# A change to a kernel

A Trainium2 kernel in raw Bass. Each change is traced through the code before it is run; then its result is given, and at the end why.

## The inputs

From the reference program:

~~~python
kernel_name = 'mk_cond_resid_d2_seqx_r4_3ade89'
~~~

The reference program's inputs, by name, type and shape:

~~~text
x: float32 [128, 64, 1024]
cond_128: float32 [128, 128]
fside_S_0: float32 [64]
L0_cond_weight: float32 [64, 16, 9]
L0_cond_c_weight: float32 [64, 128]
L1_cond_W0: float32 [128, 128]
L1_cond_b0: float32 [128]
L1_cond_W1: float32 [128, 128]
L1_cond_b1: float32 [128]
L1_cond_W2: float32 [128, 8]
L1_cond_b2: float32 [8]
L1_cond_weight: float32 [8, 64, 64, 1]
L1_cond_bias_k: float32 [8, 64]
~~~

## The kernel

This version passes the check below.

~~~python
from contextlib import ExitStack
import numpy as np
import concourse.bass as bass
from concourse import mybir
F32 = mybir.dt.float32
F32R = mybir.dt.float32r
I32 = mybir.dt.int32
ALU = mybir.AluOpType
ACT = mybir.ActivationFunctionType
AX = mybir.AxisListType
P = 128
NS, C, L = 128, 64, 1024
G, TAPS, PAD = 4, 9, 4
CG = C // G
KQ = 4
PH = 8
NJ = L // PH
JB = NJ // 32
CC = CG // KQ
SG = 2 * G
S = 4
NB = NS // S
PR = S // 2
NP = NS // 2
KE = 8
D = 128
XW = PAD + PR * L
TJ = NJ + 1
BANK = 512
def build(nc, x, cond_t, cw_t, fside, conv_w, w0, b0, w1, b1, w2, b2, mix_w, bias_k, consts, edge_bits, out):
    ctx = ExitStack()
    with ctx:
        def sb(name, shape, dt=F32):
            return ctx.enter_context(nc.sbuf_tensor(name, shape, dt))
        def ps(name, shape):
            return ctx.enter_context(nc.psum_tensor(name, shape, F32))
        def sem(name):
            return ctx.enter_context(nc.semaphore(name))
        xin = [sb(f"xin{i}", [P, XW]) for i in range(2)]
        xcol = sb("xcol", [P, PR * JB, PH, CC * SG])
        xph = [sb(f"xph{i}", [P, S, G, TJ]) for i in range(2)]
        xhi = [sb(f"xhi{i}", [P, S, G, TJ], F32R) for i in range(2)]
        xlo = [sb(f"xlo{i}", [P, S, G, TJ], F32R) for i in range(2)]
        ycol = sb("ycol", [P, PR * JB, PH * CC, 2, G])
        yz = sb("yz", [P, 4, PR, L])
        ynat = [yz[:, i] for i in range(2)]
        zout = [yz[:, 2 + i] for i in range(2)]
        mixw = yz[0:KE].rearrange("e a r l -> e (a r l)").rearrange("e (o p) -> e o p", p=P)
        mixt = sb("mixt", [P, CG, G, NS])
        mixv = [sb(f"mixv{i}", [P, PR, P]) for i in range(2)]
        wraw = sb("wraw", [P, 2, G, P])
        whi = sb("whi", [P, 2, G, P], F32R)
        wlo = sb("wlo", [P, 2, G, P], F32R)
        CW = 2 * P + P + C + 2
        cst = sb("cst", [P, CW])
        condt = sb("condt", [P, NS])
        cwt = sb("cwt", [P, P])
        w0s, w1s, w2s = sb("w0s", [P, D]), sb("w1s", [P, D]), sb("w2s", [P, KE])
        cols = sb("cols", [P, 3])
        b2s = sb("b2s", [1, KE])
        bks = sb("bks", [KE, P])
        ones = sb("ones", [1, P])
        ebits = sb("ebits", [P, 2], I32)
        h1, h2 = sb("h1", [P, NS]), sb("h2", [P, NS])
        negmax, esum, erec = sb("negmax", [P, 1]), sb("esum", [P, 1]), sb("erec", [P, 1])
        expv, att, attt = sb("expv", [P, KE]), sb("att", [P, KE]), sb("attt", [KE, NS])
        full = sb("full", [P, 2, NS])
        half = sb("half", [P, 2, NP])
        beta = sb("beta", [P, 2, NP])
        gam = [sb(f"gam{i}", [P, PR]) for i in range(2)]
        at = 0
        residual = cst[:, at:at + 2 * P].rearrange("p (b c) -> p b c", b=2); at += 2 * P
        ident = cst[:, at:at + P]; at += P
        same = cst[:, at:at + C]; at += C
        smask = cst[:, at:at + 2];
        yps = [ps(f"yps{g}", [P, 2, PR * NJ]) for g in range(G)]
        zps = ps("zps", [P, L])
        gps = ps("gps", [P, BANK])
        sps = ps("sps", [P, BANK])
        x_in = [sem(f"x_in{i}") for i in range(2)]
        z_out = [sem(f"z_out{i}") for i in range(2)]
        p_in, pm_in, pw_in = sem("p_in"), sem("pm_in"), sem("pw_in")
        wrapped = sem("wrapped")
        cols_made = sem("cols_made")
        turned = sem("turned")
        edged = sem("edged")
        hi_made = sem("hi_made")
        lo_made = sem("lo_made")
        conv_done = sem("conv_done")
        ycol_made = sem("ycol_made")
        ynat_made = sem("ynat_made")
        mixv_made = sem("mixv_made")
        gam_mm = sem("gam_mm")
        gam_made = sem("gam_made")
        mix_done = sem("mix_done")
        z_made = sem("z_made")
        zeroed = sem("zeroed")
        w_sum, w_hi, w_lo = sem("w_sum"), sem("w_hi"), sem("w_lo")
        mm, gelu, sm, b_act, b_dve, agg_mm, agg_out = (sem(n) for n in (
            "mm", "gelu", "sm", "b_act", "b_dve", "agg_mm", "agg_out"))
        def x_rows(t, pair):
            return t.rearrange("(n s) (g c) l -> n c (s g) l", s=2, g=G)[bass.ds(pair, 1)].rearrange(
                "n c q l -> (n c) q l")
        block = ctx.enter_context(nc.Block())
        @block.sync
        def _(sp):
            def load(n, slot):
                if not (isinstance(n, int) and n < 2):
                    sp.wait_ge(cols_made, n - 1)
                for r in range(PR):
                    sp.dma_start(xin[slot][:, PAD + r * L:PAD + r * L + L], x_rows(x, 2 * n + r)).then_inc(x_in[slot], 16)
            def store(n, slot):
                for r in range(PR):
                    sp.wait_ge(z_made, 2 * n + r + 1)
                    sp.dma_start(x_rows(out, 2 * n + r), zout[slot][:, r]).then_inc(z_out[slot], 16)
            sp.dma_start(wraw[:], conv_w).then_inc(pw_in, 16)
            sp.dma_start(cst[:], consts).then_inc(pw_in, 16)
            sp.dma_start(ebits[:], edge_bits).then_inc(pw_in, 16)
            load(0, 0)
            load(1, 1)
            load(2, 0)
            load(3, 1)
            with sp.Fori(0, NB // 2 - 2) as i:
                for c in range(2):
                    load(2 * i + c + 4, c)
                    store(2 * i + c, c)
            for n in range(NB - 4, NB):
                store(n, n % 2)
            for slot in range(2):
                sp.wait_ge(z_out[slot], 32 * (NB // 2))
        @block.gpsimd
        def _(pool):
            nc.gpsimd.memset(ones[:], 1.0).then_inc(zeroed, 1)
            pool.wait_ge(w_hi, 1)
            nc.gpsimd.tensor_tensor(wlo[:], wraw[:], whi[:].bitcast(F32), ALU.subtract).then_inc(w_lo, 1)
            def low(n, slot):
                for h in range(2):
                    pool.wait_ge(hi_made, 2 * n + h + 1)
                    g = slice(2 * h, 2 * h + 2)
                    nc.gpsimd.tensor_tensor(xlo[slot][:, :, g], xph[slot][:, :, g], xhi[slot][:, :, g].bitcast(F32),
                                            ALU.subtract).then_inc(lo_made, 1)
            def matrices(n, slot):
                if not (isinstance(n, int) and n < 2):
                    pool.wait_ge(mix_done, 2 * n - 2)
                for r in range(PR):
                    nc.gpsimd.tensor_tensor(
                        mixv[slot][:, r].rearrange("p (c s g) -> p c s g", c=CG, s=2),
                        mixt[:, :, :, bass.ds(4 * n + 2 * r, 2)].rearrange("p c g s -> p c s g"),
                        smask.unsqueeze(1).unsqueeze(3).broadcast_to([P, CG, 2, G]),
                        ALU.mult).then_inc(mixv_made, 1)
            low(0, 0)
            low(1, 1)
            pool.wait_ge(agg_out, C // 4)
            matrices(0, 0)
            low(2, 0)
            matrices(1, 1)
            low(3, 1)
            matrices(2, 0)
            low(4, 0)
            with pool.Fori(1, NB // 2 - 2) as i:
                for c in range(2):
                    matrices(2 * i + c + 1, 1 - c)
                    low(2 * i + c + 3, 1 - c)
            matrices(NB - 3, 1)
            low(NB - 1, 1)
            matrices(NB - 2, 0)
            matrices(NB - 1, 1)
        @block.scalar
        def _(act):
            for k, (dst, src) in enumerate((
                    (condt, cond_t), (w0s, w0), (w1s, w1), (w2s, w2), (cwt, cw_t))):
                act.dma_start(dst[:], src).then_inc(p_in, 16)
            for k, src in enumerate((b0, b1, fside)):
                act.dma_start(cols[:, k:k + 1], src).then_inc(p_in, 16)
            act.dma_start(b2s[:], b2).then_inc(p_in, 16)
            act.dma_start(bks[:], bias_k).then_inc(pm_in, 16)
            act.dma_start(mixw, mix_w).then_inc(pm_in, 16)
            def wrap(n, slot):
                act.wait_ge(x_in[slot], 32 * (n // 2 + 1) if isinstance(n, int) else 16 * n + 32 - 16 * slot)
                nc.scalar.activation(xin[slot][:, 0:PAD], xin[slot][:, PR * L:], ACT.Copy).then_inc(wrapped, 1)
            def high(n, slot):
                act.wait_ge(edged, 3 * n + 3)
                for h in range(2):
                    if not (isinstance(n, int) and n < 2):
                        act.wait_ge(conv_done, 4 * n - 6 + 2 * h)
                    g = slice(2 * h, 2 * h + 2)
                    nc.scalar.activation(xhi[slot][:, :, g], xph[slot][:, :, g], ACT.Copy).then_inc(hi_made, 1)
            def evacuate(n, slot):
                for r in range(PR):
                    act.wait_ge(gam_mm, 2 * n + r + 1)
                    nc.scalar.activation(gam[slot][:, r:r + 1], gps[:, 2 * slot + r:2 * slot + r + 1], ACT.Identity,
                                         bias=beta[:, 1, bass.ds(2 * n + r, 1)]).then_inc(gam_made, 1)
                    act.wait_ge(gam_made, 2 * n + r + 1)
                    act.wait_ge(mix_done, 2 * n + r + 1)
                    if r == 0 and not (isinstance(n, int) and n < 2):
                        act.wait_ge(z_out[slot], 32 * (n // 2) if isinstance(n, int) else 16 * n - 16 * slot)
                    nc.scalar.activation(
                        zout[slot][:, r].rearrange("p (b j q) -> p b q j", b=JB, q=PH),
                        zps[:].rearrange("p (b q j) -> p b q j", b=JB, q=PH), ACT.Identity,
                        bias=gam[slot][:, r:r + 1]).then_inc(z_made, 1)
            def around(n, slot):
                wrap(n + 4, slot)
                evacuate(n, slot)
                high(n + 3, 1 - slot)
            act.wait_ge(w_sum, 1)
            nc.scalar.activation(whi[:], wraw[:], ACT.Copy).then_inc(w_hi, 1)
            wrap(0, 0)
            wrap(1, 1)
            act.wait_ge(p_in, 16 * 9)
            act.wait_ge(mm, 1)
            nc.scalar.activation(h1[:], sps[:, 0:NS], ACT.Gelu, bias=cols[:, 0:1]).then_inc(gelu, 1)
            act.wait_ge(mm, 2)
            nc.scalar.activation(h2[:], sps[:, NS:2 * NS], ACT.Gelu, bias=cols[:, 1:2]).then_inc(gelu, 1)
            act.wait_ge(sm, 1)
            nc.scalar.activation(expv[:], sps[:, 2 * NS:2 * NS + KE], ACT.Exp, bias=negmax[:],
                                 accum_out=esum[:]).then_inc(gelu, 1)
            act.wait_ge(mm, 4)
            nc.scalar.activation(attt[:], sps[0:KE, 3 * NS:4 * NS], ACT.Copy).then_inc(gelu, 1)
            nc.scalar.activation(full[:, 0], gps[:, 0:NS], ACT.Identity, bias=cols[:, 2:3]).then_inc(b_act, 1)
            act.wait_ge(mm, 5)
            nc.scalar.activation(full[:, 1], gps[:, NS:2 * NS], ACT.Copy).then_inc(b_act, 1)
            high(0, 0)
            high(1, 1)
            wrap(2, 0)
            high(2, 0)
            wrap(3, 1)
            act.wait_ge(b_dve, 4)
            for n in range(2):
                around(n, n)
            with act.Fori(1, NB // 2 - 2) as i:
                for c in range(2):
                    around(2 * i + c, c)
            evacuate(NB - 4, 0)
            high(NB - 1, 1)
            for n in range(NB - 3, NB):
                evacuate(n, n % 2)
        @block.vector
        def _(dve):
            def columns(n, slot):
                dve.wait_ge(wrapped, n + 1)
                if not (isinstance(n, int) and n < 1):
                    dve.wait_ge(turned, 2 * n)
                nc.vector.transpose(
                    xcol[:].rearrange("q b p c -> q (b p c)"),
                    xin[slot][:, 0:PR * L].rearrange("q (b j p) -> q b p j", j=32, p=PH)).then_inc(cols_made, 1)
            def phases(n, slot, r):
                if r == 0:
                    dve.wait_ge(cols_made, n + 1)
                    if not (isinstance(n, int) and n < 2):
                        dve.wait_ge(lo_made, 2 * n - 2)
                nc.vector.transpose(
                    xph[slot][:, 2 * r:2 * r + 2, :, 0:NJ].rearrange("q s g (b j) -> q b (s g) j", j=32),
                    xcol[:, JB * r:JB * r + JB].rearrange("q b p (c h) -> q b h (p c)", c=CC)).then_inc(turned, 1)
            def edges(n, slot):
                v = xph[slot][:].bitcast(I32).rearrange("q (r s) g j -> q r (s g) j", r=PR)
                dve.wait_ge(turned, 2 * n + 2)
                for r in range(PR):
                    nc.vector.tensor_scalar(v[:, r, :, NJ], v[:, (r + 1) % PR, :, 0], ebits[:, 0:1], None,
                                            ALU.bitwise_and).then_inc(edged, 1)
                dve.wait_ge(edged, 3 * n + 2)
                nc.vector.tensor_scalar(v[:, :, :, 0], v[:, :, :, 0], ebits[:, 1:2], None,
                                        ALU.bitwise_and).then_inc(edged, 1)
            def y_columns(n, g):
                dve.wait_ge(conv_done, 4 * n + g + 1)
                if g == 0 and not (isinstance(n, int) and n < 1):
                    dve.wait_ge(ynat_made, n)
                nc.vector.transpose(ycol[:, :, :, :, g].rearrange("q b c s -> q s b c"),
                                    yps[g][:].rearrange("q s (b j) -> q s b j", j=32)).then_inc(ycol_made, 1)
            def y_natural(n, slot):
                dve.wait_ge(ycol_made, 4 * n + 4)
                if not (isinstance(n, int) and n < 2):
                    dve.wait_ge(mix_done, 2 * n - 2)
                nc.vector.transpose(ynat[slot].rearrange("q r c -> q (r c)"),
                                    ycol[:].rearrange("q b c s g -> q (b c s g)")).then_inc(ynat_made, 1)
            def ahead(n, slot):
                columns(n, slot)
                phases(n, slot, 0)
                phases(n, slot, 1)
                edges(n, slot)
            dve.wait_ge(pw_in, 48)
            nc.vector.tensor_tensor(wraw[:], wraw[:], residual.unsqueeze(2).broadcast_to([P, 2, G, P]),
                                    ALU.add).then_inc(w_sum, 1)
            ahead(0, 0)
            dve.wait_ge(mm, 3)
            nc.vector.tensor_reduce(negmax[:], sps[:, 2 * NS:2 * NS + KE], AX.X, ALU.max, negate=True).then_inc(sm, 1)
            dve.wait_ge(gelu, 3)
            nc.vector.reciprocal(erec[:], esum[:]).then_inc(sm, 1)
            dve.wait_ge(sm, 2)
            nc.vector.tensor_scalar(att[:], expv[:], erec[:], None, ALU.mult).then_inc(sm, 1)
            dve.wait_ge(b_act, 2)
            for k in range(2):
                nc.vector.tensor_scalar(half[:, k], full[:, k, 0::2], smask[:, 0:1], None, ALU.mult).then_inc(b_dve, 1)
            for k in range(2):
                dve.wait_ge(b_dve, 1 + k)
                nc.vector.scalar_tensor_tensor(out=beta[:, k], in0=full[:, k, 1::2], scalar=smask[:, 1:2],
                                               in1=half[:, k], op0=ALU.mult, op1=ALU.add).then_inc(b_dve, 1)
            for a in range(C // 4):
                dve.wait_ge(agg_mm, a + 1)
                nc.vector.tensor_tensor(
                    mixt[:].rearrange("p c g b -> p (c g) b")[:, 4 * a:4 * a + 4],
                    yps[a % G][:].rearrange("p s (o b) -> p (s o) b", b=NS),
                    same[:, 4 * a:4 * a + 4].unsqueeze(2).broadcast_to([P, 4, NS]), ALU.add).then_inc(agg_out, 1)
            ahead(1, 1)
            ahead(2, 0)
            def step(n, slot, more=True):
                y_columns(n, 0)
                if more:
                    columns(n + 3, 1 - slot)
                y_columns(n, 1)
                if more:
                    phases(n + 3, 1 - slot, 0)
                y_columns(n, 2)
                if more:
                    phases(n + 3, 1 - slot, 1)
                y_columns(n, 3)
                if more:
                    edges(n + 3, 1 - slot)
                y_natural(n, slot)
            for n in range(2):
                step(n, n)
            with dve.Fori(1, NB // 2 - 2) as i:
                for c in range(2):
                    step(2 * i + c, c)
            step(NB - 4, 0)
            for n in range(NB - 3, NB):
                step(n, n % 2, more=False)
        @block.tensor
        def _(pe):
            pe.wait_ge(p_in, 16 * 9)
            nc.tensor.matmul(sps[:, 0:NS], w0s[:], condt[:], start=True, stop=True).then_inc(mm, 1)
            nc.tensor.matmul(gps[:, 0:NS], cwt[:], condt[:], start=True, stop=True)
            pe.wait_ge(gelu, 1)
            nc.tensor.matmul(sps[:, NS:2 * NS], w1s[:], h1[:], start=True, stop=True).then_inc(mm, 1)
            pe.wait_ge(gelu, 2)
            pe.wait_ge(zeroed, 1)
            nc.tensor.matmul(sps[:, 2 * NS:2 * NS + KE], h2[:], w2s[:], start=True, stop=False)
            nc.tensor.matmul(sps[:, 2 * NS:2 * NS + KE], ones[:], b2s[:], start=False, stop=True).then_inc(mm, 1)
            pe.wait_ge(sm, 3)
            pe.wait_ge(pw_in, 48)
            nc.tensor.matmul(sps[0:KE, 3 * NS:4 * NS], att[:], ident, start=True, stop=True).then_inc(mm, 1)
            pe.wait_ge(gelu, 4)
            pe.wait_ge(pm_in, 32)
            pe.wait_ge(b_act, 1)
            nc.tensor.matmul(gps[:, NS:2 * NS], bks[:], attt[:], start=True, stop=True).then_inc(mm, 1)
            for a in range(C // 4):
                if a >= G:
                    pe.wait_ge(agg_out, a - G + 1)
                for o in range(4):
                    last = nc.tensor.matmul(
                        yps[a % G][:, o // 2, o % 2 * NS:o % 2 * NS + NS], mixw[:, 4 * a + o], attt[:],
                        start=True, stop=True)
                last.then_inc(agg_mm, 1)
            pe.wait_ge(w_lo, 1)
            pe.wait_ge(agg_out, C // 4)
            def conv(n, slot, g):
                if g % 2 == 0:
                    pe.wait_ge(lo_made, 2 * n + g // 2 + 1)
                if not (isinstance(n, int) and n < 1):
                    pe.wait_ge(ycol_made, 4 * n - 3 + g)
                parts = [(wlo, xhi), (whi, xlo), (whi, xhi)]
                for i, (w, v) in enumerate(parts):
                    for b in range(2):
                        last = nc.tensor.matmul(yps[g][:].rearrange("p s (r j) -> p s r j", r=PR), w[:, b, g],
                                                v[slot][:, :, g, b:b + NJ].rearrange("p (r s) j -> p s r j", r=PR),
                                                start=i + b == 0, stop=i == 2 and b == 1)
                last.then_inc(conv_done, 1)
            def mix(n, slot, r):
                if r == 0:
                    pe.wait_ge(ynat_made, n + 1)
                pe.wait_ge(mixv_made, 2 * n + r + 1)
                if isinstance(n, int) and n + r < 1:
                    pe.wait_ge(b_act, 2)
                else:
                    pe.wait_ge(gam_made, 2 * n + r)
                nc.tensor.matmul(gps[:, 2 * slot + r:2 * slot + r + 1], mixv[slot][:, r], beta[:, 0, bass.ds(2 * n + r, 1)],
                                 start=True, stop=True).then_inc(gam_mm, 1)
                if not (isinstance(n, int) and n < 1 and r == 0):
                    pe.wait_ge(z_made, 2 * n + r)
                for h in range(2):
                    cut = slice(BANK * h, BANK * h + BANK)
                    last = nc.tensor.matmul(zps[:, cut], mixv[slot][:, r], ynat[slot][:, r, cut], start=True, stop=True)
                last.then_inc(mix_done, 1)
            def both(n, slot):
                conv(n, slot, 0)
                mix(n - 1, 1 - slot, 0)
                conv(n, slot, 1)
                conv(n, slot, 2)
                mix(n - 1, 1 - slot, 1)
                conv(n, slot, 3)
            for g in range(G):
                conv(0, 0, g)
            pe.wait_ge(b_dve, 4)
            both(1, 1)
            both(2, 0)
            with pe.Fori(1, NB // 2 - 1) as i:
                both(2 * i + 1, 1)
                both(2 * i + 2, 0)
            both(NB - 1, 1)
            mix(NB - 1, 1, 0)
            mix(NB - 1, 1, 1)
def constants():
    k, r = np.arange(P) // 32, np.arange(P) % 32
    phase, cc = r // CC, r % CC
    alike = (k[:, None] == k) & (cc[:, None] == cc)
    gap = phase[:, None] - phase
    residual = [alike & (gap == TAPS // 2), alike & (gap + PH == TAPS // 2)]
    c, s, g = np.arange(P) // SG, np.arange(P) // G % 2, np.arange(P) % G
    o = np.arange(C)
    same = (c[:, None] == o // G) & (g[:, None] == o % G)
    smask = s[:, None] == np.arange(2)
    ebits = -np.stack([phase < PAD, phase >= PAD], 1).astype(np.int32)
    return np.concatenate([*residual, np.eye(P) > 0, same, smask], 1).astype(np.float32), ebits
def rows(v):
    v = v.reshape(-1, G, CG).transpose(0, 2, 1)[:, :, None, :]
    return np.broadcast_to(v, (v.shape[0], CG, 2, G)).reshape(-1, P)
def conv_places(w):
    w = w.reshape(G, KQ, CC, KQ, CC, TAPS).transpose(3, 4, 0, 1, 2, 5)
    at = np.zeros((KQ, PH, CC, 2, G, KQ, PH, CC), w.dtype)
    for b in range(2):
        for p in range(PH):
            for q in range(PH):
                if 0 <= p - q + PH * b < TAPS:
                    at[:, p, :, b, :, :, q, :] = w[..., p - q + PH * b]
    return at.reshape(P, 2, G, P)
def kernel(**inputs):
    import concourse.bacc as bacc
    from concourse.bass_utils import run_bass_kernel_spmd
    a = {n: np.asarray(v) for n, v in inputs.items()}
    mix_w = a["L1_cond_weight"].reshape(KE, G, CG, C).transpose(0, 2, 1, 3).reshape(KE * C, C)
    consts, ebits = constants()
    arrays = {
        "x": a["x"], "cond_t": a["cond_128"].T, "cw_t": rows(a["L0_cond_c_weight"].T),
        "fside": rows(a["fside_S_0"]).T, "conv_w": conv_places(a["L0_cond_weight"]),
        "w0": a["L1_cond_W0"], "b0": a["L1_cond_b0"][:, None], "w1": a["L1_cond_W1"], "b1": a["L1_cond_b1"][:, None],
        "w2": a["L1_cond_W2"], "b2": a["L1_cond_b2"][None], "mix_w": rows(mix_w).reshape(KE, C, P),
        "bias_k": rows(a["L1_cond_bias_k"]), "consts": consts, "ebits": ebits,
    }
    arrays = {f"in_{n}": np.ascontiguousarray(v) for n, v in arrays.items()}
    nc = bacc.Bacc("TRN2", target_bir_lowering=False, num_devices=1)
    args = [nc.dram_tensor(n, v.shape, mybir.dt.from_np(v.dtype), kind="ExternalInput").ap() for n, v in arrays.items()]
    args.append(nc.dram_tensor("out", (NS, C, L), F32, kind="ExternalOutput").ap())
    build(nc, *args)
    r = run_bass_kernel_spmd(nc, [arrays], core_ids=[0])
    return r.results[0]["out"]
~~~

## The check

Each version is built for the chip and then run in the instruction-level simulator with its race detector on. The run must end, and the outputs must be finite and agree with the reference within bounds. A version can fail by a data race, a semaphore race, a deadlock, NaN or inf, wrong values, a read of memory that it has not written, or a refusal by the build. The simulator fills memory that was never written with NaN and refuses most reads of bytes that still belong to an earlier tile.

## Change 1, to the kernel above

~~~diff
--- before.py
+++ after.py
@@ -27,7 +27,15 @@
 XW = PAD + PR * L
 TJ = NJ + 1
 BANK = 512
-def build(nc, x, cond_t, cw_t, fside, conv_w, w0, b0, w1, b1, w2, b2, mix_w, bias_k, consts, edge_bits, out):
+AO = BANK // NP
+EX = 2 * KE + 1
+MLP_PARTS = {"condt": NS, "w0": D, "w1": D, "w2": KE, "b0": 1, "b1": 1, "fside": 1,
+             "smask": 2,
+             "parity": 2,
+             "pairs": NP,
+             "ones": P, "b2": KE}
+MLP_COLS = sum(MLP_PARTS.values())
+def build(nc, x, conv_w, mlp, cond_w, mix_w, edge_bits, out):
     ctx = ExitStack()
     with ctx:
         def sb(name, shape, dt=F32):
@@ -42,44 +50,37 @@
         xhi = [sb(f"xhi{i}", [P, S, G, TJ], F32R) for i in range(2)]
         xlo = [sb(f"xlo{i}", [P, S, G, TJ], F32R) for i in range(2)]
         ycol = sb("ycol", [P, PR * JB, PH * CC, 2, G])
-        yz = sb("yz", [P, 4, PR, L])
-        ynat = [yz[:, i] for i in range(2)]
-        zout = [yz[:, 2 + i] for i in range(2)]
-        mixw = yz[0:KE].rearrange("e a r l -> e (a r l)").rearrange("e (o p) -> e o p", p=P)
-        mixt = sb("mixt", [P, CG, G, NS])
+        ynat = [sb(f"ynat{i}", [P, PR, L]) for i in range(2)]
+        zout = [sb(f"zout{i}", [P, PR, L]) for i in range(2)]
+        mixt = sb("mixt", [P, CG, G, NP])
         mixv = [sb(f"mixv{i}", [P, PR, P]) for i in range(2)]
-        wraw = sb("wraw", [P, 2, G, P])
+        wraw = sb("wraw", [P, 2 * G + 2, P])
         whi = sb("whi", [P, 2, G, P], F32R)
         wlo = sb("wlo", [P, 2, G, P], F32R)
-        CW = 2 * P + P + C + 2
-        cst = sb("cst", [P, CW])
-        condt = sb("condt", [P, NS])
-        cwt = sb("cwt", [P, P])
-        w0s, w1s, w2s = sb("w0s", [P, D]), sb("w1s", [P, D]), sb("w2s", [P, KE])
-        cols = sb("cols", [P, 3])
-        b2s = sb("b2s", [1, KE])
-        bks = sb("bks", [KE, P])
-        ones = sb("ones", [1, P])
+        wsum = wraw[:, 0:2 * G].rearrange("p (b g) c -> p b g c", b=2)
+        residual = wraw[:, 2 * G:]
+        mixw = sb("mixw", [EX, C + 1, P])
+        mlps = sb("mlps", [P, MLP_COLS])
+        cut = dict(zip(MLP_PARTS, np.cumsum([0, *MLP_PARTS.values()])))
+        condt, w0s, w1s, w2s, b0s, b1s, fsides, smask, parity, pairs, ones, b2s = (
+            mlps[:, cut[n]:cut[n] + MLP_PARTS[n]] for n in MLP_PARTS)
+        cws = sb("cws", [P, 2, P])
         ebits = sb("ebits", [P, 2], I32)
         h1, h2 = sb("h1", [P, NS]), sb("h2", [P, NS])
         negmax, esum, erec = sb("negmax", [P, 1]), sb("esum", [P, 1]), sb("erec", [P, 1])
-        expv, att, attt = sb("expv", [P, KE]), sb("att", [P, KE]), sb("attt", [KE, NS])
-        full = sb("full", [P, 2, NS])
-        half = sb("half", [P, 2, NP])
+        expv = sb("expv", [P, KE])
+        att = sb("att", [P, EX])
+        attt = sb("attt", [EX, NP])
         beta = sb("beta", [P, 2, NP])
         gam = [sb(f"gam{i}", [P, PR]) for i in range(2)]
-        at = 0
-        residual = cst[:, at:at + 2 * P].rearrange("p (b c) -> p b c", b=2); at += 2 * P
-        ident = cst[:, at:at + P]; at += P
-        same = cst[:, at:at + C]; at += C
-        smask = cst[:, at:at + 2];
         yps = [ps(f"yps{g}", [P, 2, PR * NJ]) for g in range(G)]
         zps = ps("zps", [P, L])
         gps = ps("gps", [P, BANK])
         sps = ps("sps", [P, BANK])
         x_in = [sem(f"x_in{i}") for i in range(2)]
         z_out = [sem(f"z_out{i}") for i in range(2)]
-        p_in, pm_in, pw_in = sem("p_in"), sem("pm_in"), sem("pw_in")
+        mlp_in, cw_in, w_in, e_in, mix_in = (sem(n) for n in (
+            "mlp_in", "cw_in", "w_in", "e_in", "mix_in"))
         wrapped = sem("wrapped")
         cols_made = sem("cols_made")
         turned = sem("turned")
@@ -94,10 +95,15 @@
         gam_made = sem("gam_made")
         mix_done = sem("mix_done")
         z_made = sem("z_made")
-        zeroed = sem("zeroed")
-        w_sum, w_hi, w_lo = sem("w_sum"), sem("w_hi"), sem("w_lo")
-        mm, gelu, sm, b_act, b_dve, agg_mm, agg_out = (sem(n) for n in (
-            "mm", "gelu", "sm", "b_act", "b_dve", "agg_mm", "agg_out"))
+        w_sum = sem("w_sum")
+        w_hi, w_lo = sem("w_hi"), sem("w_lo")
+        mm = sem("mm")
+        act_mlp = sem("act_mlp")
+        soft = sem("soft")
+        beta_mm = sem("beta_mm")
+        beta_made = sem("beta_made")
+        agg_mm = sem("agg_mm")
+        agg_out = sem("agg_out")
         def x_rows(t, pair):
             return t.rearrange("(n s) (g c) l -> n c (s g) l", s=2, g=G)[bass.ds(pair, 1)].rearrange(
                 "n c q l -> (n c) q l")
@@ -113,26 +119,26 @@
                 for r in range(PR):
                     sp.wait_ge(z_made, 2 * n + r + 1)
                     sp.dma_start(x_rows(out, 2 * n + r), zout[slot][:, r]).then_inc(z_out[slot], 16)
-            sp.dma_start(wraw[:], conv_w).then_inc(pw_in, 16)
-            sp.dma_start(cst[:], consts).then_inc(pw_in, 16)
-            sp.dma_start(ebits[:], edge_bits).then_inc(pw_in, 16)
             load(0, 0)
-            load(1, 1)
-            load(2, 0)
-            load(3, 1)
-            with sp.Fori(0, NB // 2 - 2) as i:
+            sp.dma_start(wraw[:], conv_w).then_inc(w_in, 16)
+            for n in range(1, 6):
+                load(n, n % 2)
+            store(0, 0)
+            with sp.Fori(1, NB // 2 - 2) as i:
                 for c in range(2):
                     load(2 * i + c + 4, c)
-                    store(2 * i + c, c)
-            for n in range(NB - 4, NB):
+                    store(2 * i + c - 1, 1 - c)
+            for n in range(NB - 5, NB):
                 store(n, n % 2)
             for slot in range(2):
                 sp.wait_ge(z_out[slot], 32 * (NB // 2))
         @block.gpsimd
         def _(pool):
-            nc.gpsimd.memset(ones[:], 1.0).then_inc(zeroed, 1)
+            pool.wait_ge(w_in, 16)
+            nc.gpsimd.tensor_tensor(wsum, wsum, residual.unsqueeze(2).broadcast_to([P, 2, G, P]),
+                                    ALU.add).then_inc(w_sum, 1)
             pool.wait_ge(w_hi, 1)
-            nc.gpsimd.tensor_tensor(wlo[:], wraw[:], whi[:].bitcast(F32), ALU.subtract).then_inc(w_lo, 1)
+            nc.gpsimd.tensor_tensor(wlo[:], wsum, whi[:].bitcast(F32), ALU.subtract).then_inc(w_lo, 1)
             def low(n, slot):
                 for h in range(2):
                     pool.wait_ge(hi_made, 2 * n + h + 1)
@@ -145,14 +151,14 @@
                 for r in range(PR):
                     nc.gpsimd.tensor_tensor(
                         mixv[slot][:, r].rearrange("p (c s g) -> p c s g", c=CG, s=2),
-                        mixt[:, :, :, bass.ds(4 * n + 2 * r, 2)].rearrange("p c g s -> p c s g"),
+                        mixt[:, :, :, bass.ds(2 * n + r, 1)].rearrange("p c g o -> p c o g").broadcast_to([P, CG, 2, G]),
                         smask.unsqueeze(1).unsqueeze(3).broadcast_to([P, CG, 2, G]),
                         ALU.mult).then_inc(mixv_made, 1)
             low(0, 0)
             low(1, 1)
-            pool.wait_ge(agg_out, C // 4)
+            low(2, 0)
+            pool.wait_ge(agg_out, C // AO)
             matrices(0, 0)
-            low(2, 0)
             matrices(1, 1)
             low(3, 1)
             matrices(2, 0)
@@ -167,14 +173,10 @@
             matrices(NB - 1, 1)
         @block.scalar
         def _(act):
-            for k, (dst, src) in enumerate((
-                    (condt, cond_t), (w0s, w0), (w1s, w1), (w2s, w2), (cwt, cw_t))):
-                act.dma_start(dst[:], src).then_inc(p_in, 16)
-            for k, src in enumerate((b0, b1, fside)):
-                act.dma_start(cols[:, k:k + 1], src).then_inc(p_in, 16)
-            act.dma_start(b2s[:], b2).then_inc(p_in, 16)
-            act.dma_start(bks[:], bias_k).then_inc(pm_in, 16)
-            act.dma_start(mixw, mix_w).then_inc(pm_in, 16)
+            act.dma_start(mlps[:], mlp).then_inc(mlp_in, 16)
+            act.dma_start(ebits[:], edge_bits).then_inc(e_in, 16)
+            act.dma_start(mixw[:], mix_w).then_inc(mix_in, 16)
+            act.dma_start(cws[:], cond_w).then_inc(cw_in, 16)
             def wrap(n, slot):
                 act.wait_ge(x_in[slot], 32 * (n // 2 + 1) if isinstance(n, int) else 16 * n + 32 - 16 * slot)
                 nc.scalar.activation(xin[slot][:, 0:PAD], xin[slot][:, PR * L:], ACT.Copy).then_inc(wrapped, 1)
@@ -198,41 +200,57 @@
                         zout[slot][:, r].rearrange("p (b j q) -> p b q j", b=JB, q=PH),
                         zps[:].rearrange("p (b q j) -> p b q j", b=JB, q=PH), ACT.Identity,
                         bias=gam[slot][:, r:r + 1]).then_inc(z_made, 1)
+            def gather(a):
+                act.wait_ge(agg_mm, a + 1)
+                nc.scalar.activation(mixt[:].rearrange("p c g b -> p (c g b)")[:, AO * NP * a:AO * NP * (a + 1)],
+                                     zps[:, BANK * (a % 2):BANK * (a % 2) + BANK], ACT.Copy).then_inc(agg_out, 1)
+            act.wait_ge(mlp_in, 16)
+            act.wait_ge(mm, 1)
+            nc.scalar.activation(h1[:], sps[:, 0:NS], ACT.Gelu, bias=b0s).then_inc(act_mlp, 1)
+            wrap(0, 0)
+            act.wait_ge(mm, 2)
+            nc.scalar.activation(h2[:], sps[:, NS:2 * NS], ACT.Gelu, bias=b1s).then_inc(act_mlp, 1)
+            act.wait_ge(w_sum, 1)
+            nc.scalar.activation(whi[:], wsum, ACT.Copy).then_inc(w_hi, 1)
+            act.wait_ge(soft, 1)
+            nc.scalar.activation(expv[:], sps[:, 2 * NS:2 * NS + KE], ACT.Exp, bias=negmax[:],
+                                 accum_out=esum[:]).then_inc(act_mlp, 1)
+            wrap(1, 1)
+            high(0, 0)
+            act.wait_ge(mm, 4)
+            nc.scalar.activation(attt[:], sps[0:EX, 3 * NS:3 * NS + NP], ACT.Copy).then_inc(act_mlp, 1)
+            wrap(2, 0)
+            act.wait_ge(beta_mm, 1)
+            nc.scalar.activation(beta[:, 0], gps[:, NP:2 * NP], ACT.Identity, bias=fsides).then_inc(beta_made, 1)
+            act.wait_ge(beta_mm, 2)
+            nc.scalar.activation(beta[:, 1], gps[:, 2 * NP:3 * NP], ACT.Copy).then_inc(beta_made, 1)
+            gather(0)
+            gather(1)
+            high(1, 1)
+            gather(2)
+            gather(3)
+            wrap(3, 1)
+            high(2, 0)
+            gather(4)
+            gather(5)
+            wrap(4, 0)
+            gather(6)
+            gather(7)
+            high(3, 1)
+            act.wait_ge(beta_made, 2)
             def around(n, slot):
-                wrap(n + 4, slot)
                 evacuate(n, slot)
-                high(n + 3, 1 - slot)
-            act.wait_ge(w_sum, 1)
-            nc.scalar.activation(whi[:], wraw[:], ACT.Copy).then_inc(w_hi, 1)
-            wrap(0, 0)
-            wrap(1, 1)
-            act.wait_ge(p_in, 16 * 9)
-            act.wait_ge(mm, 1)
-            nc.scalar.activation(h1[:], sps[:, 0:NS], ACT.Gelu, bias=cols[:, 0:1]).then_inc(gelu, 1)
-            act.wait_ge(mm, 2)
-            nc.scalar.activation(h2[:], sps[:, NS:2 * NS], ACT.Gelu, bias=cols[:, 1:2]).then_inc(gelu, 1)
-            act.wait_ge(sm, 1)
-            nc.scalar.activation(expv[:], sps[:, 2 * NS:2 * NS + KE], ACT.Exp, bias=negmax[:],
-                                 accum_out=esum[:]).then_inc(gelu, 1)
-            act.wait_ge(mm, 4)
-            nc.scalar.activation(attt[:], sps[0:KE, 3 * NS:4 * NS], ACT.Copy).then_inc(gelu, 1)
-            nc.scalar.activation(full[:, 0], gps[:, 0:NS], ACT.Identity, bias=cols[:, 2:3]).then_inc(b_act, 1)
-            act.wait_ge(mm, 5)
-            nc.scalar.activation(full[:, 1], gps[:, NS:2 * NS], ACT.Copy).then_inc(b_act, 1)
-            high(0, 0)
-            high(1, 1)
-            wrap(2, 0)
-            high(2, 0)
-            wrap(3, 1)
-            act.wait_ge(b_dve, 4)
+                wrap(n + 5, 1 - slot)
+                high(n + 4, slot)
             for n in range(2):
                 around(n, n)
-            with act.Fori(1, NB // 2 - 2) as i:
+            with act.Fori(1, NB // 2 - 3) as i:
                 for c in range(2):
                     around(2 * i + c, c)
-            evacuate(NB - 4, 0)
+            around(NB - 6, 0)
+            evacuate(NB - 5, 1)
             high(NB - 1, 1)
-            for n in range(NB - 3, NB):
+            for n in range(NB - 4, NB):
                 evacuate(n, n % 2)
         @block.vector
         def _(dve):
@@ -277,29 +295,17 @@
                 phases(n, slot, 0)
                 phases(n, slot, 1)
                 edges(n, slot)
-            dve.wait_ge(pw_in, 48)
-            nc.vector.tensor_tensor(wraw[:], wraw[:], residual.unsqueeze(2).broadcast_to([P, 2, G, P]),
-                                    ALU.add).then_inc(w_sum, 1)
+            dve.wait_ge(e_in, 16)
             ahead(0, 0)
             dve.wait_ge(mm, 3)
-            nc.vector.tensor_reduce(negmax[:], sps[:, 2 * NS:2 * NS + KE], AX.X, ALU.max, negate=True).then_inc(sm, 1)
-            dve.wait_ge(gelu, 3)
-            nc.vector.reciprocal(erec[:], esum[:]).then_inc(sm, 1)
-            dve.wait_ge(sm, 2)
-            nc.vector.tensor_scalar(att[:], expv[:], erec[:], None, ALU.mult).then_inc(sm, 1)
-            dve.wait_ge(b_act, 2)
+            nc.vector.tensor_reduce(negmax[:], sps[:, 2 * NS:2 * NS + KE], AX.X, ALU.max, negate=True).then_inc(soft, 1)
+            dve.wait_ge(act_mlp, 3)
+            nc.vector.reciprocal(erec[:], esum[:]).then_inc(soft, 1)
+            nc.vector.tensor_copy(att[:, 2 * KE:], parity[:, 0:1]).then_inc(soft, 1)
+            dve.wait_ge(soft, 2)
             for k in range(2):
-                nc.vector.tensor_scalar(half[:, k], full[:, k, 0::2], smask[:, 0:1], None, ALU.mult).then_inc(b_dve, 1)
-            for k in range(2):
-                dve.wait_ge(b_dve, 1 + k)
-                nc.vector.scalar_tensor_tensor(out=beta[:, k], in0=full[:, k, 1::2], scalar=smask[:, 1:2],
-                                               in1=half[:, k], op0=ALU.mult, op1=ALU.add).then_inc(b_dve, 1)
-            for a in range(C // 4):
-                dve.wait_ge(agg_mm, a + 1)
-                nc.vector.tensor_tensor(
-                    mixt[:].rearrange("p c g b -> p (c g) b")[:, 4 * a:4 * a + 4],
-                    yps[a % G][:].rearrange("p s (o b) -> p (s o) b", b=NS),
-                    same[:, 4 * a:4 * a + 4].unsqueeze(2).broadcast_to([P, 4, NS]), ALU.add).then_inc(agg_out, 1)
+                nc.vector.tensor_scalar(att[:, KE * k:KE * k + KE], expv[:], erec[:], parity[:, k:k + 1],
+                                        ALU.mult, ALU.mult).then_inc(soft, 1)
             ahead(1, 1)
             ahead(2, 0)
             def step(n, slot, more=True):
@@ -326,32 +332,29 @@
                 step(n, n % 2, more=False)
         @block.tensor
         def _(pe):
-            pe.wait_ge(p_in, 16 * 9)
-            nc.tensor.matmul(sps[:, 0:NS], w0s[:], condt[:], start=True, stop=True).then_inc(mm, 1)
-            nc.tensor.matmul(gps[:, 0:NS], cwt[:], condt[:], start=True, stop=True)
-            pe.wait_ge(gelu, 1)
-            nc.tensor.matmul(sps[:, NS:2 * NS], w1s[:], h1[:], start=True, stop=True).then_inc(mm, 1)
-            pe.wait_ge(gelu, 2)
-            pe.wait_ge(zeroed, 1)
-            nc.tensor.matmul(sps[:, 2 * NS:2 * NS + KE], h2[:], w2s[:], start=True, stop=False)
-            nc.tensor.matmul(sps[:, 2 * NS:2 * NS + KE], ones[:], b2s[:], start=False, stop=True).then_inc(mm, 1)
-            pe.wait_ge(sm, 3)
-            pe.wait_ge(pw_in, 48)
-            nc.tensor.matmul(sps[0:KE, 3 * NS:4 * NS], att[:], ident, start=True, stop=True).then_inc(mm, 1)
-            pe.wait_ge(gelu, 4)
-            pe.wait_ge(pm_in, 32)
-            pe.wait_ge(b_act, 1)
-            nc.tensor.matmul(gps[:, NS:2 * NS], bks[:], attt[:], start=True, stop=True).then_inc(mm, 1)
-            for a in range(C // 4):
-                if a >= G:
-                    pe.wait_ge(agg_out, a - G + 1)
-                for o in range(4):
-                    last = nc.tensor.matmul(
-                        yps[a % G][:, o // 2, o % 2 * NS:o % 2 * NS + NS], mixw[:, 4 * a + o], attt[:],
-                        start=True, stop=True)
+            pe.wait_ge(mlp_in, 16)
+            nc.tensor.matmul(sps[:, 0:NS], w0s, condt, start=True, stop=True).then_inc(mm, 1)
+            pe.wait_ge(act_mlp, 1)
+            nc.tensor.matmul(sps[:, NS:2 * NS], w1s, h1[:], start=True, stop=True).then_inc(mm, 1)
+            pe.wait_ge(act_mlp, 2)
+            nc.tensor.matmul(sps[:, 2 * NS:2 * NS + KE], h2[:], w2s, start=True, stop=False)
+            nc.tensor.matmul(sps[:, 2 * NS:2 * NS + KE], ones[0:1], b2s[0:1], start=False, stop=True).then_inc(mm, 1)
+            pe.wait_ge(cw_in, 16)
+            for k in range(2):
+                last = nc.tensor.matmul(gps[:, NP:2 * NP], cws[:, k], condt[:, k::2], start=k == 0, stop=k == 1)
+            last.then_inc(beta_mm, 1)
+            pe.wait_ge(soft, 5)
+            nc.tensor.matmul(sps[0:EX, 3 * NS:3 * NS + NP], att[:], pairs, start=True, stop=True).then_inc(mm, 1)
+            pe.wait_ge(act_mlp, 4)
+            pe.wait_ge(mix_in, 16)
+            nc.tensor.matmul(gps[:, 2 * NP:3 * NP], mixw[:, C], attt[:], start=True, stop=True).then_inc(beta_mm, 1)
+            def aggregate(a):
+                if a >= 2:
+                    pe.wait_ge(agg_out, a - 1)
+                for o in range(AO):
+                    last = nc.tensor.matmul(zps[:, BANK * (a % 2) + NP * o:BANK * (a % 2) + NP * o + NP],
+                                            mixw[:, AO * a + o], attt[:], start=True, stop=True)
                 last.then_inc(agg_mm, 1)
-            pe.wait_ge(w_lo, 1)
-            pe.wait_ge(agg_out, C // 4)
             def conv(n, slot, g):
                 if g % 2 == 0:
                     pe.wait_ge(lo_made, 2 * n + g // 2 + 1)
@@ -369,7 +372,7 @@
                     pe.wait_ge(ynat_made, n + 1)
                 pe.wait_ge(mixv_made, 2 * n + r + 1)
                 if isinstance(n, int) and n + r < 1:
-                    pe.wait_ge(b_act, 2)
+                    pe.wait_ge(beta_made, 2)
                 else:
                     pe.wait_ge(gam_made, 2 * n + r)
                 nc.tensor.matmul(gps[:, 2 * slot + r:2 * slot + r + 1], mixv[slot][:, r], beta[:, 0, bass.ds(2 * n + r, 1)],
@@ -377,42 +380,55 @@
                 if not (isinstance(n, int) and n < 1 and r == 0):
                     pe.wait_ge(z_made, 2 * n + r)
                 for h in range(2):
-                    cut = slice(BANK * h, BANK * h + BANK)
-                    last = nc.tensor.matmul(zps[:, cut], mixv[slot][:, r], ynat[slot][:, r, cut], start=True, stop=True)
+                    bank = slice(BANK * h, BANK * h + BANK)
+                    last = nc.tensor.matmul(zps[:, bank], mixv[slot][:, r], ynat[slot][:, r, bank], start=True, stop=True)
                 last.then_inc(mix_done, 1)
             def both(n, slot):
+                mix(n - 2, slot, 0)
                 conv(n, slot, 0)
-                mix(n - 1, 1 - slot, 0)
                 conv(n, slot, 1)
+                mix(n - 2, slot, 1)
                 conv(n, slot, 2)
-                mix(n - 1, 1 - slot, 1)
                 conv(n, slot, 3)
+            for a in range(4):
+                aggregate(a)
+            pe.wait_ge(w_lo, 1)
             for g in range(G):
                 conv(0, 0, g)
-            pe.wait_ge(b_dve, 4)
-            both(1, 1)
+            aggregate(4)
+            aggregate(5)
+            conv(1, 1, 0)
+            aggregate(6)
+            conv(1, 1, 1)
+            aggregate(7)
+            conv(1, 1, 2)
+            conv(1, 1, 3)
             both(2, 0)
-            with pe.Fori(1, NB // 2 - 1) as i:
+            both(3, 1)
+            with pe.Fori(2, NB // 2) as i:
+                both(2 * i, 0)
                 both(2 * i + 1, 1)
-                both(2 * i + 2, 0)
-            both(NB - 1, 1)
-            mix(NB - 1, 1, 0)
-            mix(NB - 1, 1, 1)
+            for n in range(NB - 2, NB):
+                for r in range(PR):
+                    mix(n, n % 2, r)
 def constants():
     k, r = np.arange(P) // 32, np.arange(P) % 32
     phase, cc = r // CC, r % CC
     alike = (k[:, None] == k) & (cc[:, None] == cc)
     gap = phase[:, None] - phase
-    residual = [alike & (gap == TAPS // 2), alike & (gap + PH == TAPS // 2)]
-    c, s, g = np.arange(P) // SG, np.arange(P) // G % 2, np.arange(P) % G
-    o = np.arange(C)
-    same = (c[:, None] == o // G) & (g[:, None] == o % G)
+    residual = np.stack([alike & (gap == TAPS // 2), alike & (gap + PH == TAPS // 2)], 1)
+    s = np.arange(P) // G % 2
     smask = s[:, None] == np.arange(2)
+    parity = np.arange(NS)[:, None] % 2 == np.arange(2)
+    pairs = np.arange(NS)[:, None] // 2 == np.arange(NP)
     ebits = -np.stack([phase < PAD, phase >= PAD], 1).astype(np.int32)
-    return np.concatenate([*residual, np.eye(P) > 0, same, smask], 1).astype(np.float32), ebits
+    return residual.astype(np.float32), smask, parity, pairs, ebits
 def rows(v):
     v = v.reshape(-1, G, CG).transpose(0, 2, 1)[:, :, None, :]
     return np.broadcast_to(v, (v.shape[0], CG, 2, G)).reshape(-1, P)
+def by_sample(v):
+    s = np.arange(P) // G % 2
+    return np.stack([np.where(s == k, v, np.zeros_like(v)) for k in range(2)])
 def conv_places(w):
     w = w.reshape(G, KQ, CC, KQ, CC, TAPS).transpose(3, 4, 0, 1, 2, 5)
     at = np.zeros((KQ, PH, CC, 2, G, KQ, PH, CC), w.dtype)
@@ -421,19 +437,30 @@
             for q in range(PH):
                 if 0 <= p - q + PH * b < TAPS:
                     at[:, p, :, b, :, :, q, :] = w[..., p - q + PH * b]
-    return at.reshape(P, 2, G, P)
+    return at.reshape(P, 2 * G, P)
 def kernel(**inputs):
     import concourse.bacc as bacc
     from concourse.bass_utils import run_bass_kernel_spmd
     a = {n: np.asarray(v) for n, v in inputs.items()}
-    mix_w = a["L1_cond_weight"].reshape(KE, G, CG, C).transpose(0, 2, 1, 3).reshape(KE * C, C)
-    consts, ebits = constants()
+    residual, smask, parity, pairs, ebits = constants()
+    out_c = a["L1_cond_weight"].reshape(KE, G, CG, C).transpose(0, 2, 1, 3).reshape(KE * C, C)
+    mix_w = by_sample(rows(out_c).reshape(KE, C, P))
+    bias_k = by_sample(rows(a["L1_cond_bias_k"]))[:, :, None]
+    same = rows(np.eye(C, dtype=np.float32).reshape(G, CG, C).transpose(1, 0, 2).reshape(C, C))
+    experts = np.concatenate([mix_w, bias_k], 2).reshape(2 * KE, C + 1, P)
+    identity = np.concatenate([same, np.zeros((1, P), np.float32)])[None]
+    mlp = np.zeros((P, MLP_COLS), np.float32)
+    at = 0
+    for name, v in {
+            "condt": a["cond_128"].T, "w0": a["L1_cond_W0"], "w1": a["L1_cond_W1"], "w2": a["L1_cond_W2"],
+            "b0": a["L1_cond_b0"][:, None], "b1": a["L1_cond_b1"][:, None], "fside": rows(a["fside_S_0"]).T,
+            "smask": smask, "parity": parity, "pairs": pairs, "ones": np.ones((1, P)), "b2": a["L1_cond_b2"][None]}.items():
+        mlp[:len(v), at:at + MLP_PARTS[name]] = v
+        at += MLP_PARTS[name]
     arrays = {
-        "x": a["x"], "cond_t": a["cond_128"].T, "cw_t": rows(a["L0_cond_c_weight"].T),
-        "fside": rows(a["fside_S_0"]).T, "conv_w": conv_places(a["L0_cond_weight"]),
-        "w0": a["L1_cond_W0"], "b0": a["L1_cond_b0"][:, None], "w1": a["L1_cond_W1"], "b1": a["L1_cond_b1"][:, None],
-        "w2": a["L1_cond_W2"], "b2": a["L1_cond_b2"][None], "mix_w": rows(mix_w).reshape(KE, C, P),
-        "bias_k": rows(a["L1_cond_bias_k"]), "consts": consts, "ebits": ebits,
+        "x": a["x"], "conv_w": np.concatenate([conv_places(a["L0_cond_weight"]), residual], 1), "mlp": mlp,
+        "cond_w": by_sample(rows(a["L0_cond_c_weight"].T)).transpose(1, 0, 2),
+        "mix_w": np.concatenate([experts, identity]), "ebits": ebits,
     }
     arrays = {f"in_{n}": np.ascontiguousarray(v) for n, v in arrays.items()}
     nc = bacc.Bacc("TRN2", target_bir_lowering=False, num_devices=1)
~~~

### Trace

1. The hunks in order.
 - Constants: `AO` = 512/64 = 8, `EX` = 17, and a packed `mlp` input.
 - Buffers: `ynat`/`zout` become separate tensors, `mixt` halves to 64 pairs, `mixw` gets its own `[17, 65, 128]`, `wraw` carries the residual, and `att`/`attt` widen to 17.
 - Semaphores: `mlp_in`, `cw_in`, `w_in`, `e_in`, `mix_in`, `act_mlp`, `soft`, `beta_mm` and `beta_made` replace `p_in`, `gelu`, `sm`, `b_act` and `b_dve`.
 - SP: six loads come first, and stores lag one more step.
 - Pool: the weight sum moves here, and `matrices` broadcasts one pair column.
 - ACT: a new prologue, `gather` from `zps`, and `around` reordered.
 - DVE: the softmax writes parity-masked halves; the beta and aggregate code is gone.
 - PE: aggregation into `zps`, beta into `gps`, and `mix` lags two.
 - Host: `by_sample`, the identity row and the packing.

2. Space per partition. `xin` 32832, `xcol` 8192, the six x buffers 49536, `ycol` 8192, `ynat`/`zout` 32768, `mixt` 16384, `mixw` 33280, `wraw` 5120, `whi`/`wlo` 8192, `mlps` 599*4 = 2396, `cws` 1024, `mixv` 2048, `h1`/`h2` 1024 and under 1.5 KiB of small tensors come to about 202 KB. The usable space is about 208 KiB, so it fits by about 10 KB.

3. Does the 17-row form compute the same values? `att` columns 0:8 hold even samples, 8:16 odd samples, and column 16 is `parity[:, 0]`. Multiplied by `pairs`, this yields 17x64, whose last row is 1 because each pair has one even sample. `mixw` rows 0:8 are zero off s=0, rows 8:16 are zero off s=1, and row 16 is the identity for both. The bias column C has a zero identity row. `condt[:, k::2]` with `cws[:, k]` accumulates both samples, and `fsides` is the bias. `gather(a)` writes 512 words at 512*a, which is o = 8a..8a+7 in (c g b) order, matching the o order of `mixw`. The values agree.

4. Operand rules. `tensor_scalar` with `erec` and `parity[:, k:k + 1]` has two fp32 pointer scalars, one shared dtype. Pool touches only SBUF. The `zps` gather covers one 2 KiB bank. `ones[0:1]` and `b2s[0:1]` give K=1. These are legal.

5. `soft`: the reduce makes 1, the reciprocal 2, the copy 3 and the two halves 5. The DVE wait for 2 stands after three issues, but all increments come from the strict-FIFO Vector engine, so the second is the reciprocal's. PE waits for 5, so all of `att` is written. `act_mlp`: h1 is 1, h2 is 2, exp is 3 and attt is 4. `mm` reaches 4 with `attt`. These counts match.

6. Who writes inputs before their first read? DVE reads `parity` after `mm` 3, which PE raised after `mlp_in`. Pool reads `smask` after `agg_out` 8, raised by ACT after its own `mlp_in` wait. `ebits` is covered by `dve.wait_ge(e_in, 16)`, and `wraw` by `w_in`, then `w_sum` and `w_hi`.

7. The `sps` bank. Each PE write follows the previous reader: `act_mlp` 1, then 2, then `soft` 5, which itself follows exp through `act_mlp` 3. Ordered.

8. The `zps` banks. Aggregate a uses bank a%2 and waits `agg_out` >= a-1, so gather a-2 has finished. Aggregate 2 waits 1 and aggregate 7 waits 6. The first mix waits `mixv_made` 1, behind `agg_out` 8. Ordered.

9. The `gps` bank. The old code had `pe.wait_ge(b_act, 1)` before its second `gps` matmul. What takes its place? PE now issues the `gps[:, NP:2 * NP]` group with `beta_mm` 1, the `attt` matmul, then `pe.wait_ge(act_mlp, 4)`, `pe.wait_ge(mix_in, 16)` and the matmul into `gps[:, 2 * NP:3 * NP]`. ACT runs the `attt` copy (which raises `act_mlp` to 4), `wrap(2, 0)`, `act.wait_ge(beta_mm, 1)` and only then reads `gps[:, NP:2 * NP]`.

10. Is that read ordered with the second write? `act_mlp` 4 precedes the read, so it says nothing about the read's end. `beta_made` 1 is raised by the read, but PE first waits on `beta_made` in `mix(0, 0, 0)`, as 2. ACT waits for `beta_mm` 2 only after the read. `mix_in` belongs to a DMA. No edge exists either way: PE may write columns 128:192 while ACT reads 64:128. `gps` is 512 fp32, one bank, and both accesses span all 128 partitions. The Trainium skill, under PSUM, states that a TensorE write and a ScalarE read in one bank and quadrant collide even at disjoint columns, and that hardware does not arbitrate. This is an unordered bank conflict. The bytes are disjoint, and in simulated time `mix_in` may separate the two.

11. Later `gps` use: `mix(0, 0, 0)` waits `beta_made` 2, and subsequent gam matmuls wait `gam_made` 2n+r. Those are guarded.

12. Deadlock in the prologue? `high(2, 0)` needs `conv_done` 2 and 4 and edges(2). conv(0) follows aggregates 0..3, which need only gathers 0 and 1, both before `high(1, 1)`. conv(1, 0) needs `lo_made` 3 from `high(1, 1)`, already issued. Aggregate 6 needs `agg_out` 5, that is gather 4, after `high(2, 0)`. `high(3, 1)` needs `conv_done` 6 and 8 and edges(3), whose `columns(3)` needs `wrap(3, 1)`, issued earlier. `columns(4)` in step(1) needs `wrap(4, 0)`, also earlier. Nothing circles.

13. A middle trip, n=10. `both(10, 0)` starts with mix(8, 0), needing `ynat_made` 9 from step(8). step(10) runs `columns(13)`, needing wrap 13 from around(8), after evacuate(8), whose mix(8, 1) follows conv(10, 1). That conv's own wait is only for y_columns(9, 1). It resolves. Matrices(8) waits `mix_done` 14, from both(8).

14. Ends. SP stores 0, 1..26, then 27..31; its loads reach 31. ACT runs around 2..25, around(26), evacuate 27, `high(31)`, then evacuates 28..31. PE runs both up to 31, then mixes 30 and 31. `load(5, 1)` waits `cols_made` 4, so columns(3) has read that slot. `wrap` waits 16n+32-16*slot, which for n=7, slot 1 is 128 = 32*4. All match.

15. Weighing: values, counts, space and loop progress hold. The one fault is the `gps` pair of step 10, possible on some schedules rather than certain. A detector that judges PSUM by bank would report it; one that judges by bytes, or only actual overlap, might let it pass. The forecast is a PSUM bank conflict between the second beta matmul and ACT's read of the first.

Verdict before the run: it fails with a data race (chance of passing: 42 in 100).

### Result

The version failed with a data race.

~~~text
PsumBankConflict: PSUM bank conflict (core 0): Activation READ(gps) and the earlier PE WRITE(gps) both use PSUM bank 6, partitions 0-31, and nothing orders them: the earlier instruction is PE instruction #8 and engine Activation is only synchronized with PE instructions through #7.
Prior Instruction I-873 :  PE Matmult wait:S[mix_in]>=16 out=[dt.float32@gps_set+128:[[512, 128], [1, 64]]] in=[dt.float32@attt_set:[[64, 17], [1, 64]], dt.float32@mixw_set+8192:[[8320, 17], [1, 128]]] start_tensor_calc=True stop_tensor_calc=True tile_size=(32, 128) tile_position=(0, 0)  update:S[beta_mm]++1
Current Instruction I-323 : ACT Activation wait:S[beta_mm]>=1 out=[dt.float32@beta_set:[[128, 128], [1, 64]]] in=[dt.float32@gps_set+64:[[512, 128], [1, 64]], dt.float32@mlps_set+394:[[599, 128], [1, 1]], 1, 0] func=ActivationFunctionType.Identity  update:S[beta_made]++1
~~~

## Trying a fix

Step 10's fault: I-873 is PE #8, the `gps+128` matmul raising `beta_mm` to 2; I-323 is ACT's `gps+64` read, waiting `beta_mm` 1. ACT's `mm` 4 wait reaches only #7. Waiting for 2 before reading cannot circle: `act_mlp` 4 comes earlier.

~~~diff
--- before.py
+++ after.py
@@ -221,7 +221,6 @@
             nc.scalar.activation(attt[:], sps[0:EX, 3 * NS:3 * NS + NP], ACT.Copy).then_inc(act_mlp, 1)
             wrap(2, 0)
-            act.wait_ge(beta_mm, 1)
+            act.wait_ge(beta_mm, 2)
             nc.scalar.activation(beta[:, 0], gps[:, NP:2 * NP], ACT.Identity, bias=fsides).then_inc(beta_made, 1)
-            act.wait_ge(beta_mm, 2)
             nc.scalar.activation(beta[:, 1], gps[:, 2 * NP:3 * NP], ACT.Copy).then_inc(beta_made, 1)
             gather(0)
~~~

Both `gps` reads now follow both beta groups, and `mix(0, 0, 0)` still waits for `beta_made` 2 before writing that bank again. PE's second group needs only `act_mlp` 4, raised before the new wait, and `mix_in`, so no cycle forms. Counts and space are unchanged. The `sps`, `zps` and `yps` handovers are guarded on recount. The remaining risk is a later fault in the aggregation or the lagged mixes that the early stop hid. Chance of passing: 88 in 100.

The patched version passed the check.

The run confirms that ordering both `gps` reads after both beta groups clears the conflict and that nothing else fails behind it; the patched version was not run on a chip. It is a cure: the missing order now exists. ACT gives up reading the first beta group while PE waits for `mix_in` or writes the second. The rest of the change stays.

## Why change 1 failed

The rule, from the Trainium skill's PSUM page, is that two engines conflict by bank and quadrant, not by address. Before the change, `pe.wait_ge(b_act, 1)` held the second `gps` matmul until the first read had finished. A run on a chip could go wrong: that page measures `PSUM_COLLISION` at disjoint columns too, with wrong data read. Whether the two accesses would overlap in time on a chip was not tested.

The trace in hindsight. Step 10 decided it, with the right columns and bank, and step 9 named the removed `b_act` wait.

Step 2 is false at "`xin` 32832": `XW` is 4 + 2*1024 = 2052 words, 8208 bytes, so two are 16416. Its "about 202 KB" should be 185476 bytes, and "about 10 KB" free should be about 27,300 bytes below about 212,800. The build was not refused.

Step 15's doubt, whether disjoint bytes might pass, is settled: the checker judges the bank and asks for an order.

To carry over. Any two of TensorE, ScalarE and VectorE that use the same quadrant of one PSUM bank need an order, at whatever columns. When two matmuls there feed another engine, check that the later write waits for the earlier read to finish, or that the reads wait for both writes; a removed wait between them is the place to look.
